# A change to a kernel

A Trainium2 kernel in raw Bass. Each change is traced through the code before it is run; then its result is given, and at the end why.

## The inputs

The reference program's inputs, by name, type and shape:

~~~text
x: float32 [64, 128, 256]
ctx_1024: float32 [64, 128, 256]
L0_attn_in_proj_w: float32 [1288, 256]
L0_attn_conv_w: float32 [768, 1, 4]
L0_attn_conv_b: float32 [768]
L0_attn_norm_w: float32 [512]
L0_attn_out_proj_w: float32 [256, 512]
L0_attn_dt_bias: float32 [8]
L0_attn_A_log: float32 [8]
L0_attn_D_param: float32 [8]
L0_xattn_Wq: float32 [256, 256]
L0_xattn_bq: float32 [256]
L0_xattn_Wk: float32 [256, 256]
L0_xattn_bk: float32 [256]
L0_xattn_Wv: float32 [256, 256]
L0_xattn_bv: float32 [256]
L0_xattn_Wo: float32 [256, 256]
L0_xattn_bo: float32 [256]
L0_ffn_wf: float32 [256, 256]
L0_ffn_uf: float32 [256, 256]
L0_ffn_bf: float32 [256]
L0_ffn_wi: float32 [256, 256]
L0_ffn_ui: float32 [256, 256]
L0_ffn_bi: float32 [256]
L0_ffn_wc: float32 [256, 256]
L0_ffn_uc: float32 [256, 256]
L0_ffn_bc: float32 [256]
L0_ffn_wo: float32 [256, 256]
L0_ffn_uo: float32 [256, 256]
L0_ffn_bo: float32 [256]
L0_ffn_in_c: float32 [256]
L1_attn_w_q: float32 [256, 256]
L1_attn_w_k: float32 [256, 64]
L1_attn_w_v: float32 [256, 64]
L1_attn_w_o: float32 [256, 256]
L1_attn_g: float32 [256]
L1_xattn_Wq: float32 [256, 256]
L1_xattn_bq: float32 [256]
L1_xattn_Wk: float32 [256, 256]
L1_xattn_bk: float32 [256]
L1_xattn_Wv: float32 [256, 256]
L1_xattn_bv: float32 [256]
L1_ffn_gate_w: float32 [8, 256]
L1_ffn_lb_bias: float32 [8]
L1_ffn_expert_gate_w: float32 [8, 128, 256]
L1_ffn_expert_up_w: float32 [8, 128, 256]
L1_ffn_expert_down_w: float32 [8, 256, 128]
L1_ffn_shared_gate_w: float32 [256, 256]
L1_ffn_shared_up_w: float32 [256, 256]
L1_ffn_shared_down_w: float32 [256, 256]
~~~

## The kernel

This version passes the check below. Parts that the changes do not touch are left out, as marked.

~~~python
from contextlib import ExitStack, contextmanager
import numpy as np
import concourse.bass as bass
from concourse import mybir
P = 128
D = 256
DI = 512
NH = 8
HD = 64
CONV = 4
XBC = DI + 2 * P
HEADS = 16
DH = 16
KV = 4
E = 8
# ... lines 16 to 20 left out
I32 = mybir.dt.int32
# ... lines 22 to 27 left out
TOKENS = 64 * P
PAIRS = E * (E - 1) // 2
SLOTS = (TOKENS + PAIRS * (P - 1)) // P
BLANKS = 4 * -(-SLOTS // 4)
R_UP, R_SLOT, R_PAIR, R_STEP, R_TOK, R_END = np.cumsum([C_END, P, 1, PAIRS, 2 * PAIRS, TOKENS // P]).tolist()
ROW = 2 * D + 4
def constant_table():
# ... lines 35 to 54 left out
    pairs = np.array([(E - 1 - j, E - 1 - i) for j in range(E) for i in range(j)])
    t[:, R_STEP:R_STEP + 2 * (PAIRS - 1)] = (D * np.diff(pairs, axis=0)).T.reshape(-1)
    t[:, R_TOK:R_TOK + TOKENS // P] = np.arange(P)[:, None] + P * np.arange(TOKENS // P)[None, :]
# ... lines 58 to 63 stand in the diff
        p_chain p_stats p_min p_act p_nd p_cum p_cumT p_kept p_stored
    """.split(),
    "layer0": """
# ... lines 67 to 69 left out
        m_cur m_xn m_tr m_xnT m_xbc m_raw m_tap m_conv2 m_conv m_z m_ztanh m_zg m_xtanh m_xbcs
        m_xtr m_g m_xt m_xdt m_xd m_gm m_cum m_rel m_exp m_M m_y m_yx m_y2 m_ss m_seed m_rs
# ... lines 72 to 88 stand in the diff
        g_sum
    """.split(),
# ... lines 91 to 102 left out
def decoder(nc, args, xo_dram, cum_dram, table, out):
# ... lines 104 to 107 left out
     gate_w, lb_bias, e_gate, e_up, e_down, sh_gate, sh_up, sh_down) = args
    NB = x.shape[0]
    NT = NB * E
    with ExitStack() as stack:
        def sb(name, shape, dt=F32):
            return stack.enter_context(nc.sbuf_tensor(name, shape, dt))
        S = {name: stack.enter_context(nc.semaphore(name))
             for name in ["const_loaded"] + [f"x_loaded{c}" for c in range(8)]}
        @contextmanager
        def phase(name):
            own = {n: nc.alloc_semaphore(name=n) for n in SIGNALS[name]}
            S.update(own)
            with nc.Block() as block_:
                yield block_
            nc.clear_and_free_semaphores(list(own.values()))
            nc.all_engine_barrier()
        bank = [stack.enter_context(nc.psum_tensor(f"bank{k}", [P, 512], F32)) for k in range(8)]
# ... lines 125 to 146 left out
        def project32(pe, out_, act, w, blocks, n0, n1):
            for k in range(blocks):
                last = pe.matmul(out_, act[:, k, :], w[:, k, n0:n1], start=k == 0, stop=k == blocks - 1)
            return last
# ... lines 151 to 156 left out
        ident = const[:, C_ID:C_ID + P]
        upper = const[:, C_UP:C_UP + P]
# ... lines 159 to 165 left out
        small = sb("small", [P, 96])
        rows = sb("rows", [P, 4 * D])
        WORK, WORKR = 11664, 2560
        work = sb("work", [P, WORK])
# ... lines 170 to 174 left out
        def parts_view(region, base, k, n):
            return region[:, base:base + 2 * k * n].rearrange("p (s k n) -> p s k n", s=2, k=k)
        def plain_view(region, base, k, n):
            return region[:, base:base + k * n].rearrange("p (k n) -> p k n", k=k)
        d_state = sb("d_state", [P, 2, P])
# ... lines 180 to 182 left out
        w_gate = sb("w_gate", [P, 2, E])
        bvr = sb("bvr", [P, 2, 2], F32R)
        col = {}
        at = [0]
# ... lines 187 to 198 left out
        gcol = small_cols("gcol", 2)
        dbq = small_cols("dbq", 2)
        dbk = small_cols("dbk", 2)
        lbb = small_cols("lbb", E)
        bqk_row = rows[:, 0:2 * D]
        bo2_row = rows[:, 2 * D:3 * D]
        bo_row = rows[:, 3 * D:4 * D]
        wpos = [0]
        def wk(n):
            a = work[:, wpos[0]:wpos[0] + n]
            wpos[0] += n
            assert wpos[0] <= WORK, wpos
            return a
# ... lines 212 to 216 left out
            return a
# ... lines 218 to 225 stand in the diff
                for j in js or range(len(jobs)):
                    _, n, _, _, sc = jobs[j]
                    scaled = sum(job[4] is not None for job in jobs[:j])
# ... lines 229 to 237 left out
            def scalar(e, js=None):
                for j in js or range(len(jobs)):
                    _, n, dst, f, _ = jobs[j]
                    e.wait_ge(S[pre + "_tr"], j + 1)
                    src = bank[j % 4][:, 0:n].rearrange("p (c r) -> p c r", r=P)
# ... lines 243 to 245 left out
            def vector(e, js=None):
                js = js or range(len(jobs))
                def scale(j):
                    if j < len(jobs) and jobs[j][4] is not None:
                        e.wait_ge(S[f"{pre}_load{j % STAGES}"], 16 * (j // STAGES + 1))
                        st = stages[j % STAGES][:, 0:jobs[j][1]]
                        e.tensor_tensor(st, st, jobs[j][4], ALU.mult).then_inc(S[pre + "_scaled"], 1)
                for j in list(js)[:2]:
                    scale(j)
                for j in js:
                    _, n, dst, f, _ = jobs[j]
                    e.wait_ge(S[pre + "_hi"], j + 1)
                    src = bank[j % 4][:, 0:n].rearrange("p (c r) -> p c r", r=P)
                    plain_, place = dst
                    if plain_:
                        e.tensor_scalar(place(1), src[:, 1:2], f, None, ALU.mult).then_inc(S[pre + "_lo"], 1)
                    else:
                        e.scalar_tensor_tensor(out=place(1), in0=src, scalar=f, in1=place(0).bitcast(F32),
                                               op0=ALU.mult, op1=ALU.subtract).then_inc(S[pre + "_lo"], 1)
                    if j + 2 in js: scale(j + 2)
            return sync, tensor, scalar, vector
        def to(view, r0):
            return False, lambda part: view[:, part, :, r0:r0 + P]
        def plain(view, r0):
            return True, lambda k: view[:, k:k + 1, r0:r0 + P]
# ... lines 271 to 294 left out
        def row_statistics(e, pre, b, src, cols, ready, factor=1.0, add=EPS):
            st, mv, x_, xh_, t_, y_ = cols
# ... lines 297 to 299 left out
            e.bn_stats(st, src).then_inc(S[pre + "_stats"], 1)
# ... lines 301 to 303 left out
            e.wait_ge(S[pre + "_aggr"], b + 1)
# ... lines 305 to 310 stand in the diff
        w_out = parts_view(w0r, 0, 4, D)
        w_cq = parts_view(w0r, 2048, 2, D)
        w_ckv = parts_view(w0r, 3072, 2, 2 * D)
# ... lines 314 to 321 left out
        jobs0 = [(in_proj[r * P:(r + 1) * P, :], D, plain(w_in, r * P), 1.0, None) for r in range(10)]
        for r in range(2):
            jobs0 += [(c_Wq[r * P:(r + 1) * P, :], D, to(w_cq, r * P), 1.0, None),
                      (c_Wk[r * P:(r + 1) * P, :], D, to(w_ckv, r * P), 1.0, None),
                      (c_Wv[r * P:(r + 1) * P, :], D, to(w_ckv, D + r * P), 1.0, None),
                      (c_Wo[r * P:(r + 1) * P, :], D, to(w_co, r * P), 1.0, None),
                      (wo[r * P:(r + 1) * P, :], D, plain(w_rxo, r * P), 1.0, None)]
# ... lines 329 to 334 stand in the diff
        bo2_in = work[:, 768:768 + D]
        CHUNK = max(1, NB // 8)
        stats0 = work[:, 1024:1024 + NB * 6].rearrange("p (b n) -> p b n", n=6)
# ... lines 338 to 350 stand in the diff
            first = p // 4 * CHUNK + p % 4
            return first, first + 4
        with phase("start") as block:
            @block.sync
# ... lines 355 to 361 stand in the diff
                e.wait_ge(S["p_stored"], 16)
            @block.gpsimd
            def _(e):
                for c in range(NB // CHUNK):
                    e.dma_start(x_res[:, c * CHUNK * D:(c + 1) * CHUNK * D].rearrange("p (b d) -> p b d", d=D),
                                x[c * CHUNK:(c + 1) * CHUNK].rearrange("b t d -> t b d")).then_inc(S[f"x_loaded{c}"], 16)
                for dst, src in ((cw, conv_w.rearrange("(j p) o k -> p j (o k)", p=P)),
                                 (cb, conv_b.rearrange("(j p) -> p j", p=P)),
                                 (expA, A_log.partition_broadcast(P)), (dtb, dt_bias.partition_broadcast(P)),
                                 (dpar, D_param.partition_broadcast(P)),
                                 (gb[:, 0:2], bf.rearrange("(j p) -> p j", p=P)),
                                 (gb[:, 2:4], bi.rearrange("(j p) -> p j", p=P)),
                                 (gb[:, 4:6], bc.rearrange("(j p) -> p j", p=P)),
                                 (inc, in_c.rearrange("(j p) -> p j", p=P)),
                                 (bvc, c_bv.rearrange("(j p) -> p j", p=P)),
                                 (bqk_row[:, 0:D], c_bq.partition_broadcast(P)),
                                 (bqk_row[:, D:2 * D], c_bk.partition_broadcast(P)),
                                 (bo2_in, c_bo.partition_broadcast(P)), (bo_row, bo.partition_broadcast(P)),
                                 (nw_row, norm_w.partition_broadcast(P))):
                    with nc.allow_non_contiguous_dma(reason="small vectors, once"):
                        e.dma_start(dst, src).then_inc(S["small_loaded"], 16)
            @block.tensor
            def _(e):
# ... lines 385 to 413 left out
                for c in range(2):
                    last = e.matmul(small_bank[:, 0:NH], const[:, C_ONE:C_ONE + P], w_dt[:, c, :], start=c == 0, stop=c == 1)
                last.then_inc(S["q_sums"], 1)
                e.wait_ge(S["q_held"], 1)
# ... lines 418 to 436 stand in the diff
                    e.wait_ge(S["q_tr"], p + 1)
                    if past(p - 3): e.wait_ge(S["q_dt"], p - 3)
                    e.activation(q_x[p % 4].rearrange("p t c i -> p (t c i)"), x_bank[p % 2][:, :], ACT.Copy)\
                        .then_inc(S["q_xT"], 1)
                for p in range(PAIRS_OF_X):
                    take(p)
# ... lines 443 to 455 stand in the diff
            def _(e):
# ... lines 457 to 509 left out
                e.wait_ge(S["bv_hi"], 1)
# ... lines 511 to 517 stand in the diff
                e.tensor_copy(tab3[:, :, 2 * NH:3 * NH], heads_of(dt))
# ... lines 519 to 524 stand in the diff
                e.tensor_copy(tab3[:, :, NH:2 * NH], heads_of(dt_bank[:, 0:NT]))
        wpos[0] = rpos[0] = 0
# ... lines 527 to 554 left out
        c_o_ = layer0_weights.enter_context(nc.sbuf_tensor("c_o_", [P, D], F32))[:, :]
# ... lines 556 to 561 stand in the diff
            two = len(pt_banks) == 2
# ... lines 563 to 601 left out
            def inverse(e, b):
# ... lines 603 to 606 left out
                e.tensor_copy(a_wide.rearrange("p (h d) -> p h d", d=DH),
                              a_ri.unsqueeze(2).to_broadcast([P, HEADS, DH])).then_inc(S[pre + "_rinv"], 1)
# ... lines 609 to 617 left out
            def take(e, b, g):
                e.wait_ge(S[pre + "_ptr"], 4 * b + g + 1)
                if past(b): e.wait_ge(S[pre + "_pv"], b)
                e.activation(PT[:, 512 * g:512 * g + 512], pt_bank[:, :], ACT.Copy).then_inc(S[pre + "_pt"], 1)
# ... lines 622 to 657 left out
        with phase("layer0") as block:
            @block.sync
            def _(e):
                def load_sums(b):
                    if past(b): e.wait_ge(S["m_y"], 2 * b)
                    if past(b): e.wait_ge(S["m_ss"], b)
                    src = cum_dram[b] if isinstance(b, int) else cum_dram[ds(b, 1)].rearrange("o n -> (o n)")
# ... lines 665 to 671 left out
                    e.dma_start(tile(xo_dram, b), r_xo_[:, :]).then_inc(S["r_store"], 16)
# ... lines 673 to 685 left out
            def _(e):
# ... lines 687 to 730 left out
                def c_transpose(b):
# ... lines 732 to 734 left out
                    for c in range(4):
                        src = (c_xn_ if c < 2 else c_ctx_)[:, (c % 2) * P:(c % 2) * P + P]
# ... lines 737 to 845 left out
            def _(e):
# ... lines 847 to 991 left out
            def _(e):
# ... lines 993 to 1035 left out
                def m_weights(b, half):
                    e.wait_ge(S["m_exp"], 2 * b + 1 + half)
                    part = m_E[:, 4 * half:4 * half + 4, :]
# ... lines 1039 to 1176 left out
                    if live(b):
                        r_update(b)
# ... lines 1179 to 1184 stand in the diff
                    e.wait_ge(S["m_cur"], b + 1)
                    if past(2 * b): e.wait_ge(S["m_y"], 2 * b)
                    e.tensor_tensor(m_xdt_.rearrange("p (h d) -> p h d", d=HD), x3,
                                    c_dt.unsqueeze(2).to_broadcast([P, NH, HD]), ALU.mult).then_inc(S["m_xdt"], 1)
                    e.wait_ge(S["m_xdt"], b + 1)
                    e.tensor_tensor(m_xD.rearrange("p (h d) -> p h d", d=HD), x3,
                                    dpar.unsqueeze(2).to_broadcast([P, NH, HD]), ALU.mult).then_inc(S["m_xd"], 1)
                def rotate(b):
# ... lines 1193 to 1195 left out
                    e.tensor_tensor(c_rot_.rearrange("p (h o d) -> p h o d", o=2, d=DH // 2),
                                    c_qk.rearrange("p (h o d) -> p h o d", o=2, d=DH // 2)[:, :, ::-1, :],
                                    const[:, C_SIN:C_SIN + DH].rearrange("p (o d) -> p o d", o=2).unsqueeze(1)
                                    .to_broadcast([P, 2 * HEADS, 2, DH // 2]), ALU.mult).then_inc(S["c_rot"], 1)
# ... lines 1200 to 1204 left out
                def step(i):
# ... lines 1206 to 1216 left out
                    b = i - 1
# ... lines 1218 to 1293 stand in the diff
        s_xn_ = wk(D)
        s_T = wr(2 * D).rearrange("p (s k t) -> p s k t", s=2, k=2)
        NR = D + 2 * KV * DH
# ... lines 1297 to 1315 left out
        g_T = wk(D)
# ... lines 1317 to 1328 stand in the diff
                def load_context(b):
                    if past(b): e.wait_ge(S["d_tr"], b)
                    e.dma_start(d_ctx_, tile(ctx, b)).then_inc(S["d_ctx"], 16)
                def step(i):
                    b = i
                    if live(b):
                        load_output(b)
                    b = i - 2
                    if live(b):
                        load_context(b)
# ... lines 1339 to 1344 stand in the diff
                    for c in range(2):
                        last = e.transpose(bank[0][:, c * P:c * P + P], s_xn_[:, c * P:c * P + P], ident)
                    last.then_inc(S["s_tr"], 1)
                def s_project(b):
                    e.wait_ge(S["s_lo"], b + 1)
                    project(e, bank[0][:, 0:NQ], s_T, w_sqkv, 2, 0, NQ).then_inc(S["s_qkv"], 1)
                def s_turn_qk(b):
                    e.wait_ge(S["s_qr"], 2 * b + 2)
                    e.wait_ge(S["s_v"], b + 1)
                    for c in range(3):
                        last = e.transpose(bank[0][:, c * P:c * P + P], s_qr_[:, c * P:c * P + P], ident)
                    last.then_inc(S["s_qtr"], 1)
                def s_out(b):
                    e.wait_ge(S["s_olo"], b + 1)
                    project(e, bank[1][:, D:2 * D], s_oT, w_so, 2, 0, D).then_inc(S["s_proj"], 1)
                def d_transpose(b):
# ... lines 1361 to 1364 left out
                    for c in range(4):
                        src = (d_xn_ if c < 2 else d_ctx_)[:, (c % 2) * P:(c % 2) * P + P]
                        last = e.transpose(bank[5][:, c * P:c * P + P], src, ident)
                    last.then_inc(S["d_tr"], 1)
                def d_project(b):
# ... lines 1370 to 1375 left out
                    project32(e, bank[6][:, 0:D], d_T[:, 2:4, :], w_dv, 2, 0, D).then_inc(S["d_vmm"], 1)
# ... lines 1377 to 1382 left out
                def d_turn(b):
                    e.wait_ge(S["d_exp"], b + 1)
                    e.transpose(bank[6][:, 0:P], d_P_, ident).then_inc(S["d_ptr"], 1)
# ... lines 1386 to 1461 left out
            def _(e):
# ... lines 1463 to 1546 left out
            def _(e):
                def lo(pre, b, dst, src, high):
                    e.wait_ge(S[pre + "hi"], b + 1)
                    e.tensor_tensor(dst, src, high.bitcast(F32), ALU.subtract).then_inc(S[pre + "lo"], 1)
# ... lines 1551 to 1554 left out
                def s_head(b):
                    e.wait_ge(S["s_xo"], 16 * (b + 1))
                    if past(b): e.wait_ge(S["s_x3"], b)
                    e.tensor_tensor(s_h_, s_xo_, v_row, ALU.add).then_inc(S["s_u"], 1)
                def s_join(b):
                    e.wait_ge(S["s_h"], b + 1)
                    e.tensor_tensor(x_res[:, ds(b * D, D)], s_h_, x_res[:, ds(b * D, D)], ALU.add).then_inc(S["s_x3"], 1)
# ... lines 1562 to 1567 left out
                def s_rotary(b):
                    e.wait_ge(S["s_qkv"], b + 1)
                    if past(b): e.wait_ge(S["s_qtr"], b)
                    rf = const[:, C_RF:C_RF + DH]
                    e.tensor_tensor(s_qr_[:, 0:D].rearrange("p (h d) -> p h d", d=DH),
                                    bank[0][:, 0:D].rearrange("p (h d) -> p h d", d=DH),
                                    rf.unsqueeze(1).to_broadcast([P, HEADS, DH]), ALU.mult).then_inc(S["s_qr"], 1)
# ... lines 1575 to 1579 left out
                    last.then_inc(S["s_qr"], 1)
                def s_residual(b):
                    e.wait_ge(S["s_proj"], b + 1)
                    e.wait_ge(S["s_xn"], b + 1)
# ... lines 1584 to 1602 left out
                def g_norm(b):
                    e.wait_ge(S["g_rs"], b + 1)
                    e.tensor_scalar(tab[:, ds(b * TAB + 3 * NH, 1)], g_cols[1][:, 0:1], 1.0, None, ALU.mult)
                    e.tensor_scalar(tab[:, ds(b * TAB + 3 * NH + 1, 1)], g_cols[5], 1.0, None, ALU.mult)
                    normed("g", b, g_xn_, x_res[:, ds(b * D, D)], g_cols, "g_tr", b)
                def g_logits(b):
# ... lines 1609 to 1614 stand in the diff
                        normed("s", b, s_xn_, x_res[:, ds(b * D, D)], s_cols, "s_tr", b)
# ... lines 1616 to 1667 left out
                        d_residual(b)
# ... lines 1669 to 1682 stand in the diff
                    e.wait_ge(S["d_xn"], b + 1)
                    e.tensor_tensor(x_res[:, ds(b * D, D)], x_res[:, ds(b * D, D)], dbv_row, ALU.add).then_inc(S["d_x4b"], 1)
                def step(i):
                    b = i - 13
                    if live(b):
                        newton("g", b, g_cols)
                    b = i - 11
                    if live(b):
                        newton("d", b, d_cols)
                        add_bias(b)
                    b = i - 8
# ... lines 1694 to 1710 stand in the diff
        wpos[0] = rpos[0] = 4096
        def by_tile(a):
            return a.rearrange("p (b e) -> p b e", e=E)
# ... lines 1714 to 1730 left out
        wpos[0] = WORK - 4 * NB
# ... lines 1732 to 1735 left out
        with phase("route") as block:
            @block.sync
            def _(e):
                e.dma_start(t_table, table[:, C_END:R_END]).then_inc(S["t_table"], 16)
                w2[0](e)
                e.wait_ge(S["w2_tr"], len(jobs2))
                w3[0](e)
            @block.tensor
            def _(e):
                w2[1](e)
                e.wait_ge(S["t_hot"], 1)
                for q in range(PAIRS):
                    last = e.matmul(bank[7][0:NB, SPARE + q:SPARE + q + 1], t_hot[:, :, q], const[:, C_ONE:C_ONE + 1],
                                    start=True, stop=True)
                last.then_inc(S["t_tiles"], 1)
                e.wait_ge(S["t_prefix"], 1)
                for g in range(4):
                    e.matmul(bank[4 + g][:, 0:SPARE], r_up, t_hot[:, 16 * g:16 * g + 16, :], start=True, stop=False)
                    e.matmul(bank[4 + g][:, 0:SPARE], const[0:NB, C_ONE:C_ONE + P], t_prod[0:NB, 16 * g:16 * g + 16, :],
                             start=False, stop=True)
                e.matmul(bank[4][:, SPARE:SPARE + PAIRS], const[0:NB, C_ONE:C_ONE + P], t_tiles[0:NB], start=True, stop=True)\
                    .then_inc(S["t_rank"], 1)
                e.wait_ge(S["w2_lo"], len(jobs2))
                w3[1](e)
                e.wait_ge(S["t_sums"], 1)
                e.matmul(bank[5][:, SPARE:SPARE + 2 * E], const[:, C_ONE:C_ONE + P], t_sums, start=True, stop=True)\
                    .then_inc(S["t_tot"], 1)
                e.wait_ge(S["t_owner"], 1)
                for c in range(2):
                    last = e.transpose(bank[6][0:1, c * P:c * P + SLOTS], t_owner[0:SLOTS, c:c + 1], ident[0:SLOTS, 0:SLOTS])
                last.then_inc(S["t_ownT"], 1)
            @block.scalar
            def _(e):
                e.activation(t_s, logits, ACT.Exp, scale=-1.0).then_inc(S["t_sig"], 1)
                w2[2](e)
                w3[2](e)
            @block.vector
            def _(e):
# ... lines 1774 to 1806 left out
                e.tensor_tensor(t_hot, t_id.unsqueeze(2).to_broadcast([P, NB, PAIRS]),
                                r_pair.unsqueeze(1).to_broadcast([P, NB, PAIRS]), ALU.is_equal).then_inc(S["t_hot"], 1)
# ... lines 1809 to 1811 left out
                e.tensor_tensor(t_prod[0:NB], r_up[0:NB, 0:NB].unsqueeze(2).to_broadcast([NB, NB, PAIRS]),
                                t_tiles[0:NB].unsqueeze(1).to_broadcast([NB, NB, PAIRS]), ALU.mult).then_inc(S["t_prefix"], 1)
# ... lines 1814 to 1821 left out
                for g in range(4):
                    of = slice(16 * g, 16 * g + 16)
# ... lines 1824 to 1841 left out
                e.tensor_reduce(t_sums[:, E:2 * E], t_mask.rearrange("p b e -> p e b"), AX.X, ALU.add).then_inc(S["t_sums"], 1)
# ... lines 1843 to 1856 left out
        wpos[0] = rpos[0] = 0
        f_row = wk(8 * ROW).rearrange("p (r d) -> p r d", r=8)
        k_row = f_row
        f_T = [wr(2 * D).rearrange("p (s k t) -> p s k t", s=2, k=2) for _ in range(2)]
        f_hT = [wr(2 * D).rearrange("p (s k t) -> p s k t", s=2, k=2) for _ in range(2)]
# ... lines 1862 to 1868 stand in the diff
            first = -(-(lag + ring) // ring) * ring
# ... lines 1870 to 1890 left out
        with phase("experts") as block:
            @block.sync
            def _(e):
                for r in range(RF):
                    e.wait_ge(S[f"f_put{r}"], 16 * (NB // RF))
                def load(i, r, turn):
                    if used(i, RK):
                        e.wait_ge(S[f"k_put{r}"], 16 * turn)
                        e.sem_inc(S["sp_passed"], 1)
                    src = slots.rearrange("(s p) d -> s p d", p=P)
                    src = src[i] if isinstance(i, int) else src[ds(i, 1)].rearrange("o p d -> p (o d)")
                    e.dma_start(k_row[:, r, :], src).then_inc(S[f"k_row{r}"], 16)
                rounds(e, SLOTS, RK, LK, lambda stage: stage(0, load))
                for r in range(RK):
                    e.wait_ge(S[f"k_put{r}"], 16 * len(range(r, SLOTS, RK)))
            @block.tensor
            def _(e):
                def transpose(i, r, turn):
                    q = r % 2
                    e.wait_ge(S["f_xn"], i + 1)
                    if used(i, 2): e.wait_ge(S["f_lo"], i - 1)
                    for c in range(2):
                        last = e.transpose(bank[6 + q][:, c * P:c * P + P], f_row[:, r, c * P:c * P + P], ident)
                    last.then_inc(S["f_tr"], 1)
# ... lines 1915 to 1926 left out
                def down(i, r, turn):
                    q = r % 2
                    e.wait_ge(S["f_hlo"], i + 1)
# ... lines 1930 to 1936 stand in the diff
                    stage(2, up)
# ... lines 1938 to 1961 left out
                def k_up(i, r, turn):
# ... lines 1963 to 1965 left out
                    for x_ in range(2):
                        of = ds(column[r, x_], 2 * P)
# ... lines 1968 to 1978 left out
                def k_down(i, r, turn):
                    q = r % 2
                    e.wait_ge(S["k_hlo"], i + 1)
                    if used(i, 2): e.wait_ge(S["k_y"], i - 1)
# ... lines 1983 to 1989 stand in the diff
                    stage(4, k_up)
# ... lines 1991 to 1994 left out
            def _(e):
# ... lines 1996 to 2042 left out
            def _(e):
                def norm(i, r, turn):
# ... lines 2045 to 2048 left out
                    src = where[:, i] if isinstance(i, int) else where[:, ds(i, 1)].rearrange("p o f -> p (o f)")
                    e.tensor_copy(f_row[:, r, 2 * D:ROW].bitcast(I32), src.bitcast(I32)).then_inc(S["f_xn"], 1)
# ... lines 2051 to 2116 left out
            def _(e):
                last_slot, last_token = e.to_reg(SLOTS * P - 1), e.to_reg(TOKENS - 1)
                def scatter(i, r, turn):
                    e.wait_ge(S["f_x6"], i + 1)
                    e.sem_inc(S["pool_passed"], 1)
                    e.indirect_dma_start(slots, bass.IndirectOffsetOnAxis(f_row[:, r, 2 * D + 3:ROW].bitcast(I32), 0),
                                         f_row[:, r, :], None, bounds_check=last_slot).then_inc(S[f"f_put{r}"], 16)
                rounds(e, NB, RF, LF, lambda stage: stage(5, scatter))
                def spread(i, r, turn):
                    e.wait_ge(S["k_y"], i + 1)
                    e.sem_inc(S["pool_passed"], 1)
                    e.indirect_dma_start(tokens_out,
                                         bass.IndirectOffsetOnAxis(k_row[:, r, 2 * D + 2:2 * D + 3].bitcast(I32), 0),
                                         k_y_[:, r, :], None, bounds_check=last_token, oob_is_err=False).then_inc(S[f"k_put{r}"], 16)
                rounds(e, SLOTS, RK, LK, lambda stage: stage(7, spread))
# ... lines 2132 to 2142 left out
def kernel(**inputs):
# ... lines 2144 to 2148 left out
    for name in _INS:
        a = _np.ascontiguousarray(inputs[name])
        arrays[f"in_{name}"] = a
        args.append(nc.dram_tensor(f"in_{name}", a.shape, mybir.dt.from_np(a.dtype), kind="ExternalInput").ap())
# ... lines 2153 to 2160 left out
~~~

## The check

Each version is built for the chip and then run in the instruction-level simulator with its race detector on. The run must end, and the outputs must be finite and agree with the reference within bounds. A version can fail by a data race, a semaphore race, a deadlock, NaN or inf, wrong values, a read of memory that it has not written, or a refusal by the build. The simulator fills memory that was never written with NaN and refuses most reads of bytes that still belong to an earlier tile. The race detector takes semaphore waits and drains, with what follows from them, as order. Queue order serves between TensorE's matmuls and transposes, except in the row-tile case below; on another engine it does not order a compute instruction's write after an earlier compute instruction's read, whatever the distance. It also counts as data races, when nothing orders them, two engines on one PSUM bank and 32-partition quadrant, reads included; two matmuls from different row tiles of one tiling mode into one bank and quadrant; and two Pool instructions in which different Q7 cores both read or both write the same 16 partitions, the cores being counted from each operand's start partition. A wait on an engine's compute instruction covers its earlier compute instructions. Most reads of SBUF or PSUM bytes last written under another tensor's name are refused, padding included.

## Change 1, to the kernel above

~~~diff
--- before.py
+++ after.py
@@ -58,6 +58,7 @@
     return t
 SIGNALS = {
     "start": """
+        l1_small l1_wg l1_whi l1_wlo b_gate q_gate
         dt_loaded small_loaded halved bias_rows_ready bo2_mm start_state bv_hi bv_lo expA_ready
         w0_load0 w0_load1 w0_load2 w0_load3 w0_load4 w0_load5 w0_load6 w0_load7 w0_scaled w0_tr w0_hi w0_lo
         q_zero q_dtw q_wdt q_sums q_tr q_xT q_dt q_held q_dtT
@@ -72,17 +73,13 @@
         m_ytr m_yhi m_ylo m_out m_x1 c_stats c_aggr c_seed c_rs c_xn c_ctx c_x1b c_tr c_hi c_lo c_q
         c_kv c_kb c_qb c_v c_rot c_cos c_qr c_qtr c_kT c_qT c_sc c_max c_exp c_ptr c_pt c_pv
         c_rec c_rinv c_rtr c_rT c_o c_ohi c_olo c_proj c_x2 r_stats r_aggr r_seed r_rs r_xn r_tr r_xnT r_fi
-        r_tfi r_go r_tg r_xo r_store r_a r_b r_d
-    """.split(),
-    "between": """
-        w1_load0 w1_load1 w1_load2 w1_load3 w1_load4 w1_load5 w1_load6 w1_load7 w1_scaled w1_tr w1_hi w1_lo b_v b_vrow b_gate l1_small
-        l1_wg l1_whi l1_wlo
+        r_tfi r_go r_tg r_xo r_store r_a r_b r_d blank_ready blank
     """.split(),
     "layer1": """
         s_shift s_guess s_n1 s_n2 s_n3 s_n4 s_n5 s_n6 s_n7 s_n8 s_n9 s_n10 s_n11
         d_shift d_guess d_n1 d_n2 d_n3 d_n4 d_n5 d_n6 d_n7 d_n8 d_n9 d_n10 d_n11
         g_shift g_guess g_n1 g_n2 g_n3 g_n4 g_n5 g_n6 g_n7 g_n8 g_n9 g_n10 g_n11
-        blank_ready blank s_xo s_u s_h s_x3 s_stats s_aggr s_seed s_rs s_xn s_tr s_hi s_lo s_qkv s_qr s_v s_qtr s_kT
+        b_v b_vrow l1_bias s_xo s_u s_h s_x3 s_stats s_aggr s_seed s_rs s_xn s_tr s_hi s_lo s_qkv s_qr s_v s_qtr s_kT
         s_qT s_sc s_max s_exp s_ptr s_pt s_ptv s_pv s_rec s_rinv s_rtr s_rT s_o s_ohi s_olo s_proj s_x4
         d_stats d_aggr d_seed d_rs d_xn d_ctx d_x4b d_tr d_xcT d_qk d_vmm d_qk_sb d_v d_sc d_max
         d_nmax d_exp d_ptr d_pt d_pv d_rinv d_x5 g_stats g_aggr g_seed g_rs g_xn g_tr g_xnT g_lg
@@ -218,8 +215,9 @@
         STAGES = 8
         def weights(pre, scratch, jobs):
             stages = [scratch[:, 512 * k:512 * k + 512] for k in range(STAGES)]
-            def sync(e):
-                for j, (rows_, n, _, _, _) in enumerate(jobs):
+            def sync(e, js=None):
+                for j in js or range(len(jobs)):
+                    rows_, n = jobs[j][0:2]
                     if past(j - STAGES + 1): e.wait_ge(S[pre + "_tr"], j - STAGES + 1)
                     e.dma_start(stages[j % STAGES][:, 0:n], rows_).then_inc(S[f"{pre}_load{j % STAGES}"], 16)
             def tensor(e, js=None):
@@ -305,6 +303,15 @@
             if past(b): e.wait_ge(S[pre + "_rs"], b)
             e.tensor_scalar(x_, mv[:, 1:2], factor, add, ALU.mult, ALU.add).then_inc(S[pre + "_seed"], 1)
             rsqrt_seed(e, pre, b, x_, xh_, t_, y_)
+        w1p = sb("w1p", [P, 2048])
+        w_uo = plain_view(w1p, 0, 2, D)
+        w_dq = plain_view(w1p, 512, 2, D)
+        w_dk = plain_view(w1p, 1024, 2, D)
+        w_dv = plain_view(w1p, 1536, 2, D)
+        NQ = D + 2 * KV * DH
+        w_s = sb("w_s", [P, 4 * NQ + 4 * D], F32R)
+        w_sqkv = parts_view(w_s, 0, 2, NQ)
+        w_so = parts_view(w_s, 4 * NQ, 2, D)
         layer0_weights = ExitStack()
         w0r = layer0_weights.enter_context(nc.sbuf_tensor("w0r", [P, 6144], F32R))
         w0p = layer0_weights.enter_context(nc.sbuf_tensor("w0p", [P, 6144], F32))
@@ -329,6 +336,11 @@
             for g, (wx, wu) in enumerate(ff):
                 jobs0 += [(wx[r * P:(r + 1) * P, :], D, plain(w_rx, g * D + r * P), 1.0, None),
                           (wu[r * P:(r + 1) * P, :], D, plain(w_ru, g * D + r * P), 0.5, None)]
+        for r in range(2):
+            jobs0 += [(uo[r * P:(r + 1) * P, :], D, plain(w_uo, r * P), 0.5, None),
+                      (d_Wq[r * P:(r + 1) * P, :], D, plain(w_dq, r * P), 1.0, None),
+                      (d_Wk[r * P:(r + 1) * P, :], D, plain(w_dk, r * P), 1.0, None),
+                      (d_Wv[r * P:(r + 1) * P, :], D, plain(w_dv, r * P), 1.0, None)]
         jobs0 += [(out_proj[r * P:(r + 1) * P, :], DI, to(w_out, r * P), 1.0, nw_row) for r in range(2)]
         w0 = weights("w0", stage0, jobs0)
         dt_stage = work[0:NH, 512:512 + D]
@@ -338,13 +350,17 @@
         pn = work[:, 1408:1408 + 4 * NB].rearrange("p (k b) -> p k b", k=4)
         q_w = work[:, 1664:1664 + 8 * 32].rearrange("p (j c n) -> p j c n", j=4, c=2)
         q_x = [work[:, 6144 + 512 * k:6656 + 512 * k].rearrange("p (t c i) -> p t c i", t=2, c=2) for k in range(4)]
-        pdt = [work[:, 8192 + 512 * k:8704 + 512 * k] for k in range(4)]
+        pdt = [work[:, 6144 + 512 * k:6656 + 512 * k] for k in range(4)]
         cumT = work[:, 10240:10752]
         q_dtT = work[:, 10752:11264]
         mean_all, rstd_all = tab3[:, :, 3 * NH], tab3[:, :, 3 * NH + 1]
         dt_bank, turned_bank, small_bank = bank[4], bank[5], bank[7]
         x_bank = [bank[5], bank[6]]
         PAIRS_OF_X = NB // 2
+        LATE = len(jobs0) - 2
+        qkv_raw = work[:, 8192:8192 + 2 * NQ].rearrange("p (k n) -> p k n", k=2)
+        so_raw = work[:, 8192 + 2 * NQ:8192 + 2 * NQ + 2 * D].rearrange("p (k n) -> p k n", k=2)
+        gate_stage = work[0:E, 11264:11264 + D]
         def heads_of(a):
             return a.rearrange("p (b h) -> p b h", h=NH)
         def pair_of(p):
@@ -355,7 +371,19 @@
             def _(e):
                 e.dma_start(const[:, :], table[:, 0:C_END]).then_inc(S["const_loaded"], 16)
                 e.dma_start(dt_stage, in_proj[DI + XBC:DI + XBC + NH, :]).then_inc(S["dt_loaded"], 16)
-                w0[0](e)
+                w0[0](e, range(PAIRS_OF_X))
+                for dst, src in ((qkv_raw[:, :, 0:D], s_wq.rearrange("(k p) n -> p k n", p=P)),
+                                 (qkv_raw[:, :, D:D + KV * DH], s_wk.rearrange("(k p) n -> p k n", p=P)),
+                                 (qkv_raw[:, :, D + KV * DH:NQ], s_wv.rearrange("(k p) n -> p k n", p=P)),
+                                 (so_raw, s_wo.rearrange("(k p) n -> p k n", p=P)),
+                                 (gcol, s_g.rearrange("(j p) -> p j", p=P)),
+                                 (dbq, d_bq.rearrange("(j p) -> p j", p=P)),
+                                 (dbk, d_bk.rearrange("(j p) -> p j", p=P)),
+                                 (lbb, lb_bias.partition_broadcast(P)),
+                                 (gate_stage, gate_w)):
+                    with nc.allow_non_contiguous_dma(reason="small vectors, once"):
+                        e.dma_start(dst, src).then_inc(S["l1_small"], 16)
+                w0[0](e, range(PAIRS_OF_X, len(jobs0)))
                 e.wait_ge(S["p_kept"], 1)
                 e.dma_start(cum_dram.rearrange("(k c) (h t) -> (c h) k t", k=NT // P, h=NH),
                             cumT.rearrange("p (k t) -> p k t", t=P)).then_inc(S["p_stored"], 16)
@@ -418,19 +446,25 @@
                 for q in range(4):
                     last = e.transpose(turned_bank[:, q * P:q * P + P], q_dtT[:, q * P:q * P + P], ident)
                 last.then_inc(S["q_dtT"], 1)
+                e.wait_ge(S["p_nd"], 1)
+                e.matmul(dt_bank[:, 0:NT], upper, pdt[3], start=True, stop=True).then_inc(S["p_cum"], 1)
+                for k in range(0, NT, P):
+                    last = e.matmul(bank[6][:, k:k + P], pdt[3][:, k:k + P], upper, start=True, stop=True)
+                last.then_inc(S["p_cumT"], 1)
                 w0[1](e, range(PAIRS_OF_X, len(jobs0)))
+                e.wait_ge(S["l1_small"], 9 * 16)
+                for c in range(2):
+                    last = e.transpose(small_bank[:, 2 * NH + c * E:2 * NH + c * E + E], gate_stage[:, c * P:c * P + P],
+                                       ident[0:E, 0:E])
+                last.then_inc(S["q_gate"], 1)
                 e.wait_ge(S["bv_lo"], 1)
+                e.wait_ge(S["b_gate"], 1)
                 e.wait_ge(S["w0_lo"], len(jobs0))
                 for k in range(2):
                     last = mm3(e, small_bank[:, D:2 * D], (bvr[:, 0, k:k + 1].to_broadcast([P, P]),
                                                            bvr[:, 1, k:k + 1].to_broadcast([P, P])),
                                (w_co[:, 0, k, :], w_co[:, 1, k, :]), k == 0, k == 1)
                 last.then_inc(S["bo2_mm"], 1)
-                e.wait_ge(S["p_nd"], 1)
-                e.matmul(dt_bank[:, 0:NT], upper, pdt[3], start=True, stop=True).then_inc(S["p_cum"], 1)
-                for k in range(0, NT, P):
-                    last = e.matmul(bank[6][:, k:k + P], pdt[3][:, k:k + P], upper, start=True, stop=True)
-                last.then_inc(S["p_cumT"], 1)
             @block.scalar
             def _(e):
                 def take(p):
@@ -443,13 +477,19 @@
                     w0[2](e, [p])
                 e.wait_ge(S["q_dt"], PAIRS_OF_X)
                 e.activation(q_dtT, dt_bank[:, :], ACT.Copy).then_inc(S["q_held"], 1)
-                w0[2](e, range(PAIRS_OF_X, len(jobs0)))
                 e.wait_ge(S["small_loaded"], 15 * 16)
                 e.activation(expA, expA, ACT.Exp).then_inc(S["expA_ready"], 1)
                 e.wait_ge(S["p_min"], 1)
                 e.activation(pdt[1], pdt[1], ACT.Exp).then_inc(S["p_chain"], 1)
                 e.wait_ge(S["p_chain"], 1)
                 e.activation(pdt[3], pdt[1], ACT.Ln, bias=const[:, C_ONE:C_ONE + 1]).then_inc(S["p_act"], 1)
+                w0[2](e, range(PAIRS_OF_X, len(jobs0)))
+                e.wait_ge(S["q_gate"], 1)
+                e.activation(w_gate[:, :, :], small_bank[:, 2 * NH:2 * NH + 2 * E].rearrange("p (k n) -> p k n", k=2),
+                             ACT.Copy).then_inc(S["b_gate"], 1)
+                e.wait_ge(S["l1_wg"], 1)
+                e.activation(w_sqkv[:, 0], qkv_raw, ACT.Copy).then_inc(S["l1_whi"], 1)
+                e.activation(w_so[:, 0], so_raw, ACT.Copy).then_inc(S["l1_whi"], 1)
                 e.wait_ge(S["p_cumT"], 1)
                 e.activation(cumT, bank[6][:, :], ACT.Copy).then_inc(S["p_kept"], 1)
             @block.vector
@@ -511,7 +551,12 @@
                 e.tensor_tensor(bvr[:, 1, :], bvc, bvr[:, 0, :].bitcast(F32), ALU.subtract).then_inc(S["bv_lo"], 1)
                 e.wait_ge(S["halved"], 2)
                 e.tensor_copy(d_state[:, :, :], inc.unsqueeze(2).to_broadcast([P, 2, P])).then_inc(S["start_state"], 1)
-                w0[3](e, range(PAIRS_OF_X, len(jobs0)))
+                e.wait_ge(S["l1_small"], 9 * 16)
+                for k in range(2):
+                    e.tensor_tensor(so_raw[:, k, k * P:k * P + P], so_raw[:, k, k * P:k * P + P], ident, ALU.add)
+                for k in range(2):
+                    last = e.tensor_scalar(qkv_raw[:, k, :], qkv_raw[:, k, :], gcol[:, k:k + 1], None, ALU.mult)
+                last.then_inc(S["l1_wg"], 1)
                 e.wait_ge(S["expA_ready"], 1)
                 e.wait_ge(S["p_act"], 1)
                 link(e.scalar_tensor_tensor(out=dt, in0=v, scalar=0.0, in1=nd, op0=ALU.max, op1=ALU.add))
@@ -519,6 +564,10 @@
                 link(e.tensor_tensor(heads_of(nd), heads_of(dt), expA.unsqueeze(1).to_broadcast([P, NB, NH]),
                                      ALU.mult))
                 e.tensor_copy(tab3[:, :, 0:NH], heads_of(nd)).then_inc(S["p_nd"], 1)
+                w0[3](e, range(PAIRS_OF_X, len(jobs0)))
+                e.wait_ge(S["l1_whi"], 2)
+                e.tensor_tensor(w_sqkv[:, 1], qkv_raw, w_sqkv[:, 0].bitcast(F32), ALU.subtract)
+                e.tensor_tensor(w_so[:, 1], so_raw, w_so[:, 0].bitcast(F32), ALU.subtract).then_inc(S["l1_wlo"], 1)
                 e.wait_ge(S["bo2_mm"], 1)
                 e.tensor_tensor(bo2_row, small_bank[:, D:2 * D], bo2_in, ALU.add).then_inc(S["bias_rows_ready"], 1)
                 e.wait_ge(S["p_cum"], 1)
@@ -556,6 +605,8 @@
         c_oT = wr(2 * D).rearrange("p (s k t) -> p s k t", s=2, k=2)
         r_xn_ = wk(D)
         r_T = wk(D).rearrange("p (k t) -> p k t", k=2)
+        slots = nc.dram_tensor("pair_rows", (BLANKS * P, ROW), F32, kind="Internal").ap()
+        blank = wk(D + 4)
         def head_cols(blk, odd, g):
             return blk * NH + 2 * g + odd
         def attention_stage(pre, qT, kT, vx, kv_of, Pb, PT, rT, sc_banks, pt_banks, o_bank, o_free):
@@ -1179,6 +1230,16 @@
                 pipeline(e, 5, step)
             @block.gpsimd
             def _(e):
+                e.memset(blank, 0.0).then_inc(S["blank_ready"], 1)
+                e.wait_ge(S["blank_ready"], 1)
+                e.iota(blank[:, D + 2:D + 3].bitcast(I32), [[0, 1]], base=TOKENS, channel_multiplier=1)\
+                    .then_inc(S["blank_ready"], 1)
+                e.wait_ge(S["blank_ready"], 2)
+                for k in range(4):
+                    rows_k = slots.rearrange("(s k p) d -> k p s d", k=4, p=P)[k]
+                    for at, n, of in ((0, D, 0), (D, D, 0), (2 * D, 4, D)):
+                        e.dma_start(rows_k[:, :, at:at + n], blank[:, of:of + n].unsqueeze(1).to_broadcast([P, BLANKS // 4, n]))\
+                            .then_inc(S["blank"], 16)
                 def scale_tokens(b):
                     x3 = m_xt_.rearrange("p (h d) -> p h d", d=HD)
                     e.wait_ge(S["m_xt"], b + 1)
@@ -1218,76 +1279,12 @@
                     if live(b):
                         scale_tokens(b)
                 pipeline(e, 5, step)
+                e.wait_ge(S["blank"], 12 * 16)
         layer0_weights.close()
-        w1r = sb("w1r", [P, 15360], F32R)
-        w1p = sb("w1p", [P, 2048])
-        w_sqkv = parts_view(w1r, 0, 2, D + 2 * KV * DH)
-        w_so = parts_view(w1r, 1536, 2, D)
+        w1r = sb("w1r", [P, 10240 + 10 * D], F32R)
         w_gu = parts_view(w1r, 0, 2, 10 * 2 * P)
-        w_dn = parts_view(w1r, 10240, 10, D)
-        w_uo = plain_view(w1p, 0, 2, D)
-        w_dq = plain_view(w1p, 512, 2, D)
-        w_dk = plain_view(w1p, 1024, 2, D)
-        w_dv = plain_view(w1p, 1536, 2, D)
+        w_dnp = [w[:, at:at + 10 * D].rearrange("p (j d) -> p j d", d=D) for w, at in ((w1r, 10240), (w_s, 0))]
         v_row, dbv_row = rows[:, 0:D], rows[:, D:2 * D]
-        NQ = D + 2 * KV * DH
-        qkv_stage = work[:, 0:2 * NQ].rearrange("p (k n) -> p k n", k=2)
-        so_stage = work[:, 768:768 + 2 * D].rearrange("p (k n) -> p k n", k=2)
-        gate_stage = work[0:E, 1280:1280 + D]
-        jobs1 = []
-        for r in range(2):
-            jobs1 += [(uo[r * P:(r + 1) * P, :], D, plain(w_uo, r * P), 0.5, None),
-                      (d_Wq[r * P:(r + 1) * P, :], D, plain(w_dq, r * P), 1.0, None),
-                      (d_Wk[r * P:(r + 1) * P, :], D, plain(w_dk, r * P), 1.0, None),
-                      (d_Wv[r * P:(r + 1) * P, :], D, plain(w_dv, r * P), 1.0, None)]
-        w1 = weights("w1", work[:, 2048:6144], jobs1)
-        with phase("between") as block:
-            @block.sync
-            def _(e):
-                for dst, src in ((qkv_stage[:, :, 0:D], s_wq.rearrange("(k p) n -> p k n", p=P)),
-                                 (qkv_stage[:, :, D:D + KV * DH], s_wk.rearrange("(k p) n -> p k n", p=P)),
-                                 (qkv_stage[:, :, D + KV * DH:NQ], s_wv.rearrange("(k p) n -> p k n", p=P)),
-                                 (so_stage, s_wo.rearrange("(k p) n -> p k n", p=P)),
-                                 (gcol, s_g.rearrange("(j p) -> p j", p=P)),
-                                 (dbq, d_bq.rearrange("(j p) -> p j", p=P)),
-                                 (dbk, d_bk.rearrange("(j p) -> p j", p=P)),
-                                 (dbv_row, d_bv.partition_broadcast(P)), (lbb, lb_bias.partition_broadcast(P)),
-                                 (gate_stage, gate_w)):
-                    with nc.allow_non_contiguous_dma(reason="small vectors, once"):
-                        e.dma_start(dst, src).then_inc(S["l1_small"], 16)
-                w1[0](e)
-            @block.tensor
-            def _(e):
-                w1[1](e)
-                e.wait_ge(S["l1_small"], 160)
-                for c in range(2):
-                    last = e.transpose(bank[4][:, c * E:c * E + E], gate_stage[:, c * P:c * P + P], ident[0:E, 0:E])
-                last.then_inc(S["w1_tr"], 1)
-                e.wait_ge(S["w1_lo"], len(jobs1))
-                project32(e, bank[5][:, 0:D], d_state[:, :, :], w_uo, 2, 0, D).then_inc(S["b_v"], 1)
-            @block.scalar
-            def _(e):
-                w1[2](e)
-                e.wait_ge(S["w1_tr"], len(jobs1) + 1)
-                e.activation(w_gate[:, :, :], bank[4][:, 0:2 * E].rearrange("p (k n) -> p k n", k=2), ACT.Copy)\
-                    .then_inc(S["b_gate"], 1)
-                e.wait_ge(S["l1_wg"], 1)
-                e.activation(w_sqkv[:, 0], qkv_stage, ACT.Copy).then_inc(S["l1_whi"], 1)
-                e.activation(w_so[:, 0], so_stage, ACT.Copy).then_inc(S["l1_whi"], 1)
-            @block.vector
-            def _(e):
-                e.wait_ge(S["l1_small"], 160)
-                for k in range(2):
-                    e.tensor_tensor(so_stage[:, k, k * P:k * P + P], so_stage[:, k, k * P:k * P + P], ident, ALU.add)
-                for k in range(2):
-                    last = e.tensor_scalar(qkv_stage[:, k, :], qkv_stage[:, k, :], gcol[:, k:k + 1], None, ALU.mult)
-                last.then_inc(S["l1_wg"], 1)
-                w1[3](e)
-                e.wait_ge(S["l1_whi"], 2)
-                e.tensor_tensor(w_sqkv[:, 1], qkv_stage, w_sqkv[:, 0].bitcast(F32), ALU.subtract)
-                e.tensor_tensor(w_so[:, 1], so_stage, w_so[:, 0].bitcast(F32), ALU.subtract).then_inc(S["l1_wlo"], 1)
-                e.wait_ge(S["b_v"], 1)
-                e.tensor_tensor(v_row, bank[5][:, 0:D], bo_row, ALU.add).then_inc(S["b_vrow"], 1)
         wpos[0] = rpos[0] = 0
         s_xo_ = wk(D)
         s_h_ = wk(D)
@@ -1317,12 +1314,10 @@
         g_mr = tiny[:, 60:62]
         att1 = attention_stage("s", s_qT_, s_kT_.unsqueeze(1).to_broadcast([P, 2, P]), s_vx, lambda h: h % KV,
                                s_P, s_PT, s_rT_, [bank[2], bank[3]], [bank[4], bank[7]], bank[1], "s_x4")
-        slots = nc.dram_tensor("pair_rows", (BLANKS * P, ROW), F32, kind="Internal").ap()
-        wpos[0] = WORK - ROW
-        blank = wk(ROW).unsqueeze(1)
         with phase("layer1") as block:
             @block.sync
             def _(e):
+                e.dma_start(dbv_row, d_bv.partition_broadcast(P)).then_inc(S["l1_bias"], 16)
                 def load_output(b):
                     if past(b): e.wait_ge(S["s_u"], b)
                     e.dma_start(s_xo_, tile(xo_dram, b)).then_inc(S["s_xo"], 16)
@@ -1339,6 +1334,7 @@
                 pipeline(e, 2, step)
             @block.tensor
             def _(e):
+                project32(e, bank[5][:, 0:D], d_state[:, :, :], w_uo, 2, 0, D).then_inc(S["b_v"], 1)
                 def s_transpose(b):
                     e.wait_ge(S["s_xn"], b + 1)
                     if past(b): e.wait_ge(S["s_qT"], 2 * b)
@@ -1609,6 +1605,9 @@
                     e.wait_ge(S["g_sum"], b + 1)
                     e.tensor_tensor(tab[:, ds(b * TAB, E)], bank[5][:, D:D + E], lbb, ALU.add).then_inc(S["g_lg"], 1)
                 e.memset(s_vx, 0.0)
+                e.wait_ge(S["b_v"], 1)
+                e.tensor_tensor(v_row, bank[5][:, 0:D], bo_row, ALU.add).then_inc(S["b_vrow"], 1)
+                e.wait_ge(S["b_vrow"], 1)
                 def step(i):
                     b = i - 2
                     if live(b):
@@ -1669,14 +1668,7 @@
                 pipeline(e, 7, step)
             @block.gpsimd
             def _(e):
-                e.memset(blank, 0.0).then_inc(S["blank_ready"], 1)
-                e.wait_ge(S["blank_ready"], 1)
-                e.iota(blank[:, 0, 2 * D + 2:2 * D + 3].bitcast(I32), [[0, 1]], base=TOKENS, channel_multiplier=1)\
-                    .then_inc(S["blank_ready"], 1)
-                e.wait_ge(S["blank_ready"], 2)
-                for k in range(4):
-                    e.dma_start(slots.rearrange("(s k p) d -> k p s d", k=4, p=P)[k],
-                                blank.to_broadcast([P, BLANKS // 4, ROW])).then_inc(S["blank"], 16)
+                e.wait_ge(S["l1_bias"], 16)
                 def newton(pre, b, cols):
                     rsqrt_newton(e, pre, b, cols[3], cols[4], cols[5])
                 def add_bias(b):
@@ -1694,17 +1686,18 @@
                     if live(b):
                         newton("s", b, s_cols)
                 pipeline(e, 13, step)
-                e.wait_ge(S["blank"], 64)
+        def to_down(x0, n, r0):
+            return False, lambda part: w_dnp[part][:, x0:x0 + n, r0:r0 + P]
         jobs2 = []
         for r in range(2):
             jobs2 += [(sh_gate[r * P:(r + 1) * P, :], D, to(w_gu, (16 + 2 * r) * P), 1.0, None),
                       (sh_up[r * P:(r + 1) * P, :], D, to(w_gu, (17 + 2 * r) * P), 1.0, None),
-                      (sh_down[r * P:(r + 1) * P, :], D, to(w_dn[:, :, E:E + 2, :], r * P), 1.0, None)]
+                      (sh_down[r * P:(r + 1) * P, :], D, to_down(E, 2, r * P), 1.0, None)]
         jobs3 = []
         for x_ in range(E):
             jobs3 += [(e_gate[x_], D, to(w_gu, x_ * 2 * P), 1.0, None), (e_up[x_], D, to(w_gu, (2 * x_ + 1) * P), 1.0, None)]
             for r in range(2):
-                jobs3.append((e_down[x_, r * P:(r + 1) * P, :], P, to(w_dn[:, :, x_:x_ + 1, :], r * P), 1.0, None))
+                jobs3.append((e_down[x_, r * P:(r + 1) * P, :], P, to_down(x_, 1, r * P), 1.0, None))
         jobs2, jobs3 = jobs2 + jobs3[:6], jobs3[6:]
         w2 = weights("w2", work[:, 0:4096], jobs2)
         w3 = weights("w3", work[:, 0:4096], jobs3)
@@ -1862,7 +1855,7 @@
         f_t = [wk(2 * P).rearrange("p (x i) -> p x i", x=2) for _ in range(2)]
         f_h_ = [wk(2 * P).rearrange("p (x i) -> p x i", x=2) for _ in range(2)]
         k_y_ = wk(8 * D).rearrange("p (r d) -> p r d", r=8)
-        w_dn2 = w_dn.rearrange("p s j d -> p s (j d)")
+        w_dn2 = [w.rearrange("p j d -> p (j d)") for w in w_dnp]
         tokens_out = out.rearrange("b t d -> (b t) d")
         assert wpos[0] <= WORK - 4 * NB
         def rounds(e, n, ring, lag, step, ahead=None):
@@ -1930,7 +1923,7 @@
                     if used(i, 2): e.wait_ge(S["f_x6"], i - 1)
                     for j in range(2):
                         last = mm3(e, bank[4 + q][:, 0:D], (f_hT[q][:, 0, j, :], f_hT[q][:, 1, j, :]),
-                                   (w_dn[:, 0, E + j, :], w_dn[:, 1, E + j, :]), j == 0, j == 1)
+                                   (w_dnp[0][:, E + j, :], w_dnp[1][:, E + j, :]), j == 0, j == 1)
                     last.then_inc(S["f_acc"], 1)
                 def shared(stage):
                     stage(1, transpose)
@@ -1983,7 +1976,7 @@
                     for x_ in range(2):
                         of = ds(column[r, x_], D)
                         last = mm3(e, bank[4 + q][:, 0:D], (f_hT[q][:, 0, x_, :], f_hT[q][:, 1, x_, :]),
-                                   (w_dn2[:, 0, of], w_dn2[:, 1, of]), x_ == 0, x_ == 1)
+                                   (w_dn2[0][:, of], w_dn2[1][:, of]), x_ == 0, x_ == 1)
                     last.then_inc(S["k_acc"], 1)
                 def slot(stage):
                     stage(3, k_transpose)
~~~

### Trace

1. Hunks in order.
 - Signals: "between" goes; `l1_*`, `b_gate`, `q_gate` join "start"; `blank_ready blank` join "layer0"; `b_v b_vrow l1_bias` join "layer1".
 - `weights`: `sync` gains `js`.
 - `w1p` and the new `w_s` are allocated before `layer0_weights`.
 - `jobs0` gains eight plain jobs before the two scaled ones.
 - `pdt` moves from work 8192 to 6144; `qkv_raw`, `so_raw`, `gate_stage` are new views.
 - Start, sync: nine `l1_small` DMAs between job 31 and job 32.
 - Start, tensor: `p_cum`/`p_cumT` move ahead of the late jobs; gate transposes into bank 7.
 - Start, scalar and vector: the dt chain moves ahead of the late jobs; the layer-1 splits are added.
 - Layer0: `blank` shrinks to D+4 and Pool fills `slots` with 12 DMAs.
 - "between" is removed; `w1r` shrinks; `w_dnp` is a list of two views.
 - Layer1: `dbv_row` load, `b_v` matmul, `v_row` add.
 - `to_down` and `w_dn2` indexing change.

2. Work ranges in start. NQ = 256 + 2·4·16 = 384. `qkv_raw` is 8192..8960, `so_raw` 8960..9472, `cumT` 10240..10752, `q_dtT` 10752..11264, `gate_stage` 11264..11520, below WORK 11664. Old `pdt` held 8192..10240; it now holds 6144..8192, exactly `q_x`. The new loads do not meet the printed views. The definition of `stage0` is left out.

3. Does `pdt` overwrite `q_x` while the tensor engine reads it? Scalar waits `q_dt` ≥ 32 before `q_dtT`, then raises `q_held`; tensor waits `q_held`, transposes, raises `q_dtT`. Scalar's own writes of `pdt[1]` follow its `q_dt` wait and `p_min`. Vector's first write of `pdt` lies in left-out lines. The printed scalar writes close by `e.wait_ge(S["q_dt"], PAIRS_OF_X)`; for the vector ones the deciding line is left out.

4. Can the new order deadlock? Sync loads jobs 0..31, its last wait being `w0_tr` ≥ 24, met inside the pair loop, and then sends the nine loads. Vector waits `l1_small` 144; three qkv, one so, gcol, dbq, dbk, lbb and gate make nine, 9·16 = 144. Vector then waits `expA_ready` and `p_act`, which scalar now gives before its late jobs, needing `small_loaded` and `p_min`. `p_min` comes in vector lines before the chain. Vector gives `p_nd`; tensor gives `p_cum`, `p_cumT` and enters job 32; all three engines then run jobs 32..41 together. Tensor gives `q_gate`; scalar gives `b_gate`, then waits `l1_wg`, already given. Vector waits `l1_whi` 2, then `bo2_mm`; tensor gives that after `b_gate` and `w0_lo` 42. Scalar's final `p_cumT` was given long before. Every wait has an earlier source.

5. Late jobs. Ten in_proj, ten in the first loop and, with `ff` taken as three pairs, twelve more give 32; plus eight plain is 40, and the out_proj jobs are 40 and 41. Vector pre-scales `list(js)[:2]` = 32 and 33, which have no factor. After job 38 `if j + 2 in js` calls `scale(40)`, after 39 `scale(41)`. It waits for load 16·(40//8+1) = 96 on `w0_load0`. Sync issues job 40 once `w0_tr` ≥ 33. Vector needs only `w0_hi` 39 before `scale(40)`, and job 38's transpose precedes any scaled wait on tensor, so no cycle forms. The load of `nw_row` is covered by `expA_ready`, which follows `small_loaded` 240; VectorE's own scaling of it is covered by `e.wait_ge(S["halved"], 2)`.

6. Banks. Late jobs use banks 0..3; `p_cum` stays in bank 4 and `p_cumT` in bank 6 untouched until vector and scalar read them. Could bank 7 collide? Gate transposes fill columns 16..32 after vector's early reads, which `p_nd` covers. Scalar's read ends at `b_gate`, and tensor waits `b_gate` before the bo2 group. Row counts differ (8 rows against 128), but both stationary operands start at partition 0, which is one row tile, and that same wait orders the two groups too. The Trainium skill says `first_mm` clears bits, not data, so the columns of bank 7 keep their values.

7. Splits. Vector adds `ident` and scales, raising `l1_wg` on its last instruction; scalar reads both buffers after it. Vector's subtracts wait `l1_whi` 2. The shapes [P,2,384] and [P,2,256] match `parts_view`, and the F32R halves lie in `w_s` under one name. Cross-phase reads stand behind the phase's `nc.all_engine_barrier()`.

8. Blank. `wk(D + 4)` is 260 columns, checked by `assert wpos[0] <= WORK`; the layer0 sum is left out. Is the filled row right? Columns 0..256 and 256..512 are zero and 512..516 come from blank[256:260], so the iota at D+2 lands at 2D+2, as before. SLOTS = 11748//128 = 91 and BLANKS = 92, hence 23 blocks for each k. Four times three DMAs is 12·16 = 192, the final wait. Memset to iota to DMA goes through `blank_ready` 1 and 2. The loop name `at` is local to that function, and to the comprehension in `w_dnp`.

9. SBUF. `w_s` is 4·384+4·256 = 2560 floats, 10240 B; `w1p` is 8192 B. After layer0, `w1r` is 12800 floats, 51200 B; with `w_s` that is 61440 B, the same as the old 15360 floats. Layer0 grows by 18432 B: w0r and w0p 49152, plus 18432, plus `c_o_` 1024 is 68608 B, against 69632 B that already fits after layer0. Any further `layer0_weights` allocation is left out, so the total cannot be formed; the visible sum is under the old peak.

10. Layer1 start. The `b_v` matmul reads `d_state` after layer0 and `w_uo` written in start. Vector waits `b_v`, writes `v_row`, waits `b_vrow`; `s_head` is later on that same engine. Can `d_transpose` overwrite bank 5 before the `v_row` add? Its wait lines are left out; its source `d_xn_` is normalised on vector after the add, so a wait on `d_xn` would cover that add. `dbv_row` is read in `add_bias` on Pool, behind `e.wait_ge(S["l1_bias"], 16)`. The `rows` halves lost their layer0 readers at the phase end.

11. Removed block: its waits on `w1_*`, `l1_small` 160 and `b_v` all have replacements, and the ten loads are now nine plus `l1_bias`.

12. Down weights. `w_dnp[1]` covers `w_s` 0..2560, whose qkv weights are last read in layer1; route writes it afterwards. `to_down(E, 2, r*P)` gives [P,2,128], and `to_down(x_, 1, …)` gives [P,1,128] against a 128-column bank view. `w_dn2[0][:, of]` keeps the same column offsets, since each part is (j d) = 2560 wide.

13. Weighing. No printed line yields a race, a cycle or a wrong byte. What remains is space in left-out lines: the layer0 work assert, and unseen layer0 tensors. Shrinking blank to 260 fits a tight but sufficient region. The riskiest new access is `pdt` over `q_x`, closed for scalar by the wait on `q_dt`; for vector the deciding line is left out. The forecast is a pass, with a build refusal over space as the main alternative.

Verdict before the run: it passes the check (chance of passing: 77 in 100).

### Result

The version passed the check. It also gave the right result on a Trainium2 chip.

## Why change 1 passed

A near version failed with a data race:

~~~text
PsumBankConflict: PSUM bank conflict (core 0): PE WRITE(bank7) and the earlier Activation READ(bank7) both use PSUM bank 7, partitions 0-31, and nothing orders them: the earlier instruction is Activation instruction #79 and engine PE is only synchronized with Activation instructions through #78.
Prior Instruction I-882 : ACT Activation wait:S[q_gate]>=1 out=[dt.float32@w_gate_set:[[16, 128], [1, 16]]] in=[dt.float32@bank7_set+16:[[512, 128], [1, 16]], 0, 1, 0] func=ActivationFunctionType.Copy  update:S[b_gate]++1
[cut]
~~~

From that version to this one:

~~~diff
--- before.py
+++ after.py
@@ -459,4 +459,5 @@
                 last.then_inc(S["q_gate"], 1)
                 e.wait_ge(S["bv_lo"], 1)
+                e.wait_ge(S["b_gate"], 1)
                 e.wait_ge(S["w0_lo"], len(jobs0))
                 for k in range(2):
~~~

The place most easily broken is bank 7 (`small_bank`). TensorE transposes the gate weights into columns 16 to 32, ScalarE copies them to `w_gate`, and TensorE then writes the bo2 group into columns 256 to 512. Disjoint columns do not help. The check counts two engines on one bank and 32-partition quadrant as a race, reads included, and the Trainium skill's PSUM page says the same pair collides on trn2 even at disjoint columns.

`e.wait_ge(S["b_gate"], 1)` keeps it right. ScalarE raises `b_gate` on that copy, so the bo2 matmuls start only after the read.

The near version lacks only this line. Its message names ScalarE instruction #79, reading bank 7 and updating `b_gate`, with PE ordered only through #78. The PE write is likely the bo2 `mm3`; the message gives no instruction for it. The other waits there do not replace it: VectorE raises `bv_lo` before its late jobs, and `e.wait_ge(S["w0_lo"], len(jobs0))` reaches ScalarE at the latest through the `w0_hi` of the late jobs, which ScalarE runs before the gate copy, so it cannot cover #79. VectorE's bank 7 read for `bo2_row` waits `bo2_mm`, hence also follows the copy.

The trace in hindsight. The forecast was right. Step 6 decided it: it named ScalarE's bank 7 read, the bo2 group and the `b_gate` wait between them. Recounted: 42 jobs, 9·16 = 144, 12·16 = 192, SLOTS 91 and BLANKS 92, `w_s` 10240 bytes.

Step 13 ranked `pdt` over `q_x` as the riskiest access, while the near version's run points to bank 7. Steps 3 (vector writes of `pdt`), 8 and 9 (space) and 10 (`d_transpose`) rested partly on left-out lines; step 5 took `ff` as three pairs, and step 13's "fits a tight but sufficient region" was a guess. The pass settles that the build finds the space and that the race detector finds no race on `pdt` or bank 5.

To carry over. When a change puts a new product into a PSUM bank and 32-partition quadrant that another group writes later, check that the later TensorE write is ordered after the new reader, not just after earlier work on that reader's engine, even if the columns are disjoint.
